# A change to a kernel

A Trainium2 kernel in raw Bass. Each change is traced through the code before it is run; then its result is given, and at the end why.

## The inputs

From the reference program:

~~~python
kernel_name = 'mk_adj_seq_d1_adj_r2_2232e3'
_drawn_inputs = setup_inputs
def setup_inputs(seed: int=0):
    np.random.seed(seed)
    _w = jnp.asarray
    def _rec_inputs():
        import jax
        import jax.numpy as jnp
        _gk = jax.random.key(seed)
        x = -0.0005207 + 1.001 * jax.random.normal(jax.random.fold_in(_gk, 1), (64, 128, 256), jnp.float32)
        _a = jax.random.bernoulli(jax.random.fold_in(_gk, 2), 0.0625, (64, 128, 128))
        _a = jnp.logical_or(_a, jnp.swapaxes(_a, -1, -2))
        _a = jnp.logical_or(_a, jnp.eye(128, dtype=bool))
        adj = _a.astype(jnp.int32)
        return (x, adj)
    x, adj = _rec_inputs()
    def _L0_gnn_setup():
        import jax, jax.numpy as jnp
        import numpy as np
        B, S, D, H = (2, 1024, 256, 8)
        HD = D // H
        EPS = 1e-05
        def _ln(x, g, b):
            mu = jnp.mean(x, axis=-1, keepdims=True)
            var = jnp.mean((x - mu) ** 2, axis=-1, keepdims=True)
            return (x - mu) * jax.lax.rsqrt(var + EPS) * g + b
        key = jax.random.key(seed)
        ks = jax.random.split(key, 16)
        x = jax.random.normal(ks[0], (B, S, D), dtype=jnp.float32)
        adj = jax.random.randint(ks[1], (B, S, S), 0, 2, dtype=jnp.int32)
        adj = adj.at[:, jnp.arange(S), jnp.arange(S)].set(1)
        edge_attr = jax.random.normal(ks[2], (B, S, S), dtype=jnp.float32)
        sc = 1.0 / np.sqrt(D)
        p = lambda k, shp: jax.random.normal(k, shp, dtype=jnp.float32) * sc
        return {'x': x, 'adj_matrix': adj, 'edge_attr_matrix': edge_attr, 'ln1_g': jnp.ones((D,)), 'ln1_b': jnp.zeros((D,)), 'ln2_g': jnp.ones((D,)), 'ln2_b': jnp.zeros((D,)), 'wq': p(ks[3], (D, D)), 'bq': jnp.zeros((D,)), 'wk': p(ks[4], (D, D)), 'bk': jnp.zeros((D,)), 'wv': p(ks[5], (D, D)), 'bv': jnp.zeros((D,)), 'wo': p(ks[6], (D, D)), 'bo': jnp.zeros((D,)), 'w1': p(ks[7], (D, 4 * D)), 'b1': jnp.zeros((4 * D,)), 'w2': p(ks[8], (4 * D, D)), 'b2': jnp.zeros((D,))}
    _L0_gnn_all = _L0_gnn_setup()
    _L0_gnn_in = {k: v for k, v in _L0_gnn_all.items() if k in ('ln1_g', 'ln1_b', 'ln2_g', 'ln2_b', 'wq', 'bq', 'wk', 'bk', 'wv', 'bv', 'wo', 'bo', 'w1', 'b1', 'w2', 'b2')}
    del _L0_gnn_all
    return {'x': x, 'adj': adj, 'L0_gnn_ln1_g': _L0_gnn_in['ln1_g'], 'L0_gnn_ln1_b': _L0_gnn_in['ln1_b'], 'L0_gnn_ln2_g': _L0_gnn_in['ln2_g'], 'L0_gnn_ln2_b': _L0_gnn_in['ln2_b'], 'L0_gnn_wq': _L0_gnn_in['wq'], 'L0_gnn_bq': _L0_gnn_in['bq'], 'L0_gnn_wk': _L0_gnn_in['wk'], 'L0_gnn_bk': _L0_gnn_in['bk'], 'L0_gnn_wv': _L0_gnn_in['wv'], 'L0_gnn_bv': _L0_gnn_in['bv'], 'L0_gnn_wo': _L0_gnn_in['wo'], 'L0_gnn_bo': _L0_gnn_in['bo'], 'L0_gnn_w1': _L0_gnn_in['w1'], 'L0_gnn_b1': _L0_gnn_in['b1'], 'L0_gnn_w2': _L0_gnn_in['w2'], 'L0_gnn_b2': _L0_gnn_in['b2']}
def setup_inputs(seed=0):
    import zlib
    import numpy as np
    out = dict(_drawn_inputs(seed))
    spreads = {'L0_gnn_ln1_g': (1.0, 0.2),
     'L0_gnn_ln1_b': (0.0, 0.1),
     'L0_gnn_ln2_g': (1.0, 0.2),
     'L0_gnn_ln2_b': (0.0, 0.1),
     'L0_gnn_bq': (0.0, 0.267),
     'L0_gnn_bk': (0.0, 0.8),
     'L0_gnn_bv': (0.0, 0.1),
     'L0_gnn_bo': (0.0, 0.1),
     'L0_gnn_b1': (0.0, 0.1),
     'L0_gnn_b2': (0.0, 0.1)}
    factors = {}
    for name, (base, spread) in spreads.items():
        noise = np.random.default_rng([zlib.crc32(name.encode()), seed]).standard_normal(out[name].shape)
        drawn = base * np.exp(spread * noise) if base else spread * noise
        out[name] = jnp.asarray(drawn.astype(out[name].dtype))
    for name, factor in factors.items():
        out[name] = (out[name] * factor).astype(out[name].dtype)
    return out
~~~

## The kernel

This version passes the check below. Parts that the changes do not touch are left out, as marked.

~~~python
from contextlib import ExitStack
import concourse.bass as bass
from concourse import mybir
ALU = mybir.AluOpType
ACT = mybir.ActivationFunctionType
F32 = mybir.dt.float32
F32R = mybir.dt.float32r
I32 = mybir.dt.int32
P = 128
D = 256
DC = D // P
NH = 8
HD = D // NH
HC = P // HD
FF = 4 * D
FC = FF // P
GG = 4
T = GG * P
HB = 4
EPS = 1e-5
SCALE = float(HD) ** -0.5
MASKED = 1e30
UNIT = 8
def gnn_layer(nc, x, adj, ln1_g, ln1_b, ln2_g, ln2_b, wq, bq, wk, bk, wv, bv, wo, bo, w1, b1, w2, b2, out):
    NG = x.shape[0] // GG
# ... lines 26 to 28 left out
    ROWS = T // UNIT
    with ExitStack() as ctx:
        def sb(name, shape, dt=F32):
            return ctx.enter_context(nc.sbuf_tensor(name, shape, dt))
        def sem(name):
            return ctx.enter_context(nc.semaphore(name))
# ... lines 35 to 52 left out
        st1 = sb("st1", [P, GG, 6])
        mv1 = sb("mv1", [P, GG, 2])
        ve1 = sb("ve1", [P, GG])
        rs1 = sb("rs1", [P, GG])
        nx = sb("nx", [P, GG, D])
        nxT_hi = sb("nxT_hi", [P, DC, T], F32R)
# ... lines 59 to 68 left out
        r_wide = sb("r_wide", [P, D])
# ... lines 70 to 87 left out
        att = ctx.enter_context(nc.psum_tensor("att", [P, 4, 512], F32))
        step = ctx.enter_context(nc.psum_tensor("step", [P, 2, 512], F32))
        mlp = ctx.enter_context(nc.psum_tensor("mlp", [P, 2, 512], F32))
# ... lines 91 to 95 left out
        s_bcol, d_bcol, s_bo, d_bo = sem("s_bcol"), sem("d_bcol"), sem("s_bo"), sem("d_bo")
        d_st1, d_mv1, p_ve1, p_rs1, d_nx = sem("d_st1"), sem("d_mv1"), sem("p_ve1"), sem("p_rs1"), sem("d_nx")
        s_nxT, a_nxT, d_nxT = sem("s_nxT"), sem("a_nxT"), sem("d_nxT")
        s_qk, a_qk, s_v, d_v = sem("s_qk"), sem("a_qk"), sem("s_v"), sem("d_v")
        d_adj, d_bias, p_xbo = sem("d_adj"), sem("d_bias"), sem("p_xbo")
        s_score, d_score, a_prob = sem("s_score"), sem("d_score"), sem("a_prob")
        s_probT, a_probT, d_probT = sem("s_probT"), sem("a_probT"), sem("d_probT")
        d_rinv, d_rwide, s_rT, a_rT = sem("d_rinv"), sem("d_rwide"), sem("s_rT"), sem("a_rT")
        s_oT, d_oT, a_oThi, d_oTlo = sem("s_oT"), sem("d_oT"), sem("a_oThi"), sem("d_oTlo")
        s_proj, d_x1, d_st2, d_mv2 = sem("s_proj"), sem("d_x1"), sem("d_st2"), sem("d_mv2")
# ... lines 106 to 109 left out
        PER = UNIT // GG
        HALF = UNIT // DC
        def wait(eng, semaphore, value):
            if not isinstance(value, int) or value > 0:
                eng.wait_ge(semaphore, value)
        def split_product(psum, w, n_from, n_to, a_hi, a_lo, k, first, last, skip=False):
            for t, (l, r) in enumerate(((lo[w], a_hi), (hi[w], a_lo), (hi[w], a_hi))):
                mm = nc.tensor.matmul(psum, l[:, k, n_from:n_to], r, start=first and t == 0, stop=last and t == 2)
            return mm
        def split_product_rows(psum, a_hi, a_lo, w, k, first, last, skip=False):
            for t, (l, r) in enumerate(((a_hi, lo[w]), (a_lo, hi[w]), (a_hi, hi[w]))):
                mm = nc.tensor.matmul(psum, l, r[:, k, :], start=first and t == 0, stop=last and t == 2,
                                      skip_group_check=skip)
            return mm
        block = ctx.enter_context(nc.Block())
        FIRST, LAST = 3, NG - 2
        def pipeline(eng, body):
            for i in range(FIRST):
                body(UNIT * i, lambda k: 0 <= i + k < NG)
            with eng.Fori(UNIT * FIRST, UNIT * LAST + 1, UNIT) as base:
                body(base, lambda k: True)
            for i in range(LAST + 1, NG + 2):
                body(UNIT * i, lambda k: 0 <= i + k < NG)
        @block.sync
        def _(sp):
            def load_x(g):
                sp.dma_start(x_in[:, :, :], xs[bass.ds(g * ROWS, T), :].rearrange("(j p) d -> p j d", p=P)).then_inc(dma_x, 16)
            def load_adj(g):
                sp.dma_start(adj_in[:, :, :], adjs[bass.ds(g * ROWS, T), :].rearrange("(j p) d -> p j d", p=P)).then_inc(dma_adj, 16)
            load_x(0)
            with nc.allow_non_contiguous_dma(reason="vectors onto partitions, once"):
                for n, vec in enumerate((ln1_g, ln1_b, ln2_g, ln2_b)):
                    sp.dma_start(ln_cols[:, n, :], vec.rearrange("(k p) -> p k", p=P)).then_inc(dma_small, 16)
                for n, vec in enumerate((bq, bk, bv, b1)):
                    k = vec.shape[0] // P
                    sp.dma_start(bias_in[:, DC * n:DC * n + k], vec.rearrange("(k p) -> p k", p=P)).then_inc(dma_small, 16)
            for dst, vec in ((bo_row, bo), (b2_row, b2)):
                sp.dma_start(dst[:, :], vec.rearrange("(a d) -> a d", a=1).to_broadcast([P, D])).then_inc(dma_small, 16)
            for n, w in (("wq", wq), ("wk", wk), ("wv", wv)):
                sp.dma_start(raw[n][:, :, :], w.rearrange("(k p) n -> p k n", p=P)).then_inc(dma_qkv, 16)
            load_adj(0)
            for n, w in (("wo", wo), ("w1", w1), ("w2", w2)):
                sp.dma_start(raw[n][:, :, :], w.rearrange("(k p) n -> p k n", p=P)).then_inc(dma_rest, 16)
            def body(base, has):
                if has(1):
                    sp.wait_ge(d_nx, base + UNIT)
                    sp.wait_ge(p_xbo, base + UNIT)
                    sp.sem_inc(sp_alone, 1)
                    load_x(base + UNIT)
                    sp.wait_ge(d_bias, base + UNIT)
                    sp.sem_inc(sp_alone, 1)
                    load_adj(base + UNIT)
                if has(-2):
                    sp.wait_ge(d_y, base - UNIT)
                    sp.sem_inc(sp_alone, 1)
                    sp.dma_start(outs[bass.ds((base - 2 * UNIT) * ROWS, T), :].rearrange("(j p) d -> p j d", p=P),
                                 y[:, :, :]).then_inc(dma_out, 16)
            pipeline(sp, body)
            sp.wait_ge(dma_out, 16 * NG)
        @block.gpsimd
        def _(pool):
            pool.memset(ident[:, :], 0.0).then_inc(p_const, 1)
            pool.memset(eps_t[:, :], EPS).then_inc(p_const, 1)
            pool.memset(mhalf[:, :], -0.5).then_inc(p_const, 1)
            pool.wait_ge(p_const, 3)
            pool.affine_select(out=ident[:, :], in_=ident[:, :], compare_op=ALU.not_equal, fill=1.0, base=0,
                               pattern=[[-1, P]], channel_multiplier=1).then_inc(p_ident, 1)
            def rstd(mv, ve, rs, js, d_mv, p_ve, p_rs, at, inc):
                j0, j1 = js
                pool.wait_ge(d_mv, at)
                pool.tensor_tensor(ve[:, j0:j1], mv[:, j0:j1, 1], eps_t[:, j0:j1], ALU.add).then_inc(p_ve, inc)
                pool.wait_ge(p_ve, at)
                pool.tensor_tensor(rs[:, j0:j1], ve[:, j0:j1], mhalf[:, j0:j1], ALU.pow).then_inc(p_rs, inc)
            def add_bo(ga, j):
                wait(pool, d_x1, ga - UNIT + PER * (j + 1))
                pool.wait_ge(dma_x, 2 * ga + 16)
                pool.tensor_tensor(x_bo[:, j, :], x_in[:, j, :], bo_row[:, :], ALU.add).then_inc(p_xbo, PER)
            def add_b2(g, j):
                pool.wait_ge(d_x1, g + PER * (j + 1))
                wait(pool, d_y, g - UNIT)
                pool.sem_inc(p_alone, 1)
                pool.tensor_tensor(x1_b2[:, bass.ds(((g // UNIT) % 2) * (GG * D) + j * D, D)], x1[:, j, :],
                                   b2_row[:, :], ALU.add).then_inc(p_x1b2, PER)
            def rstd2(g, j):
                rstd(mv2, ve2, rs2, (j, j + 1), d_mv2, p_ve2, p_rs2, g + PER * (j + 1), PER)
            rstd(mv1, ve1, rs1, (0, GG), d_mv1, p_ve1, p_rs1, UNIT, UNIT)
            pool.wait_ge(d_bo, 1)
            for j in range(GG):
                add_bo(0, j)
            def body(base, has):
                if has(-1):
                    rstd2(base - UNIT, 3)
                    if has(0):
                        add_bo(base, 3)
                    add_b2(base - UNIT, 3)
                if has(0):
                    rstd2(base, 0)
                if has(1):
                    rstd(mv1, ve1, rs1, (0, GG), d_mv1, p_ve1, p_rs1, base + 2 * UNIT, UNIT)
                    add_bo(base + UNIT, 0)
                if has(0):
                    rstd2(base, 1)
                    add_b2(base, 0)
                    add_b2(base, 1)
                if has(1):
                    add_bo(base + UNIT, 1)
                if has(0):
                    rstd2(base, 2)
                    add_b2(base, 2)
                if has(1):
                    add_bo(base + UNIT, 2)
            pipeline(pool, body)
        @block.tensor
        def _(pe):
# ... lines 224 to 227 left out
            for n, ln_b, chunks in (("wq", 1, DC), ("wk", 1, DC), ("wv", 1, DC), ("w1", 3, FC)):
                for m in range(chunks):
                    for k in range(DC):
                        mm = nc.tensor.matmul(att[:, 0, col:col + 1], raw[n][:, k, m * P:(m + 1) * P],
                                              ln_cols[:, ln_b, k:k + 1], start=(k == 0), stop=(k == DC - 1))
                    col += 1
            mm.then_inc(s_bcol, 1)
            pe.wait_ge(d_bcol, 1)
            for k in range(DC):
                mm = nc.tensor.matmul(att[:, 1, 0:D], bias_col[:, 2 * DC + k:2 * DC + k + 1].to_broadcast([P, P]),
                                      raw["wo"][:, k, :], start=(k == 0), stop=(k == DC - 1))
            mm.then_inc(s_bo, 1)
            pe.wait_ge(p_ident, 1)
            def nx_transpose(ga, k, freed=None):
                if freed is not None:
                    pe.wait_ge(a_h, freed)
                if k == 0:
                    pe.wait_ge(d_nx, ga + UNIT)
                for j in range(GG):
                    mm = nc.tensor.transpose(step[:, k, j * P:(j + 1) * P], nx[:, j, k * P:(k + 1) * P], ident[:, :])
                mm.then_inc(s_nxT, HALF)
            def project_qk(ga, m):
                if m == 0:
                    pe.wait_ge(d_nxT, ga + UNIT)
                if m >= 2:
                    pe.wait_ge(a_qk, ga + PER * (m - 1))
                w, c0 = ("wq", "wk")[m % 2], (m // 2) * P
                for k in range(DC):
                    mm = split_product(step[:, m % 2, :], w, c0, c0 + P, nxT_hi[:, k, :], nxT_lo[:, k, :], k,
                                       k == 0, k == DC - 1)
                mm.then_inc(s_qk, PER)
            def project_v(g, j):
                if j == 3:
                    pe.wait_ge(a_rT, g + PER * 2)
                to = att[:, 2 if j == 3 else 3, D:2 * D]
                for k in range(DC):
                    mm = split_product_rows(to, nxT_hi[:, k, j * P:(j + 1) * P],
                                            nxT_lo[:, k, j * P:(j + 1) * P], "wv", k, k == 0, k == DC - 1)
                mm.then_inc(s_v, PER)
            def scores(g, j):
                wait(pe, d_x1, g + PER * (j - 1))
                for hh in range(NH):
                    if j == 0 and hh % HC == 0:
                        pe.wait_ge(a_qk, g + 2 * PER * (hh // HC + 1))
                    r0 = (hh % HC) * HD
                    mm = nc.tensor.matmul(att[:, hh % 4, (hh // 4) * P:(hh // 4 + 1) * P],
                                          qT[r0:r0 + HD, hh // HC, j * P:(j + 1) * P],
                                          kT[r0:r0 + HD, hh // HC, j * P:(j + 1) * P], start=True, stop=True,
                                          tile_position=(r0, 0))
                mm.then_inc(s_score, PER)
            def prob_transpose(g, j, others):
                if others is not None:
                    pe.wait_ge(d_score, others)
                else:
                    pe.wait_ge(d_x1, g + PER * j)
                for half in range(2):
                    pe.wait_ge(a_prob, g + PER * j + half + 1)
                    for i in range(4):
                        mm = nc.tensor.transpose(att[:, half, i * P:(i + 1) * P], prob[:, j % 2, 4 * half + i, :],
                                                 ident[:, :])
                    mm.then_inc(s_probT, 1)
                pe.wait_ge(d_rwide, g + PER * (j + 1))
                for c in range(DC):
                    mm = nc.tensor.transpose(att[:, 2, c * P:(c + 1) * P], r_wide[:, c * P:(c + 1) * P], ident[:, :])
                mm.then_inc(s_rT, PER)
            def weigh_values(g, j, last_v):
                pe.wait_ge(d_v, last_v)
                pe.wait_ge(a_probT, g + PER * (j + 1))
                pe.wait_ge(d_probT, g + PER * (j + 1))
                for hh in range(NH):
                    p0 = (hh % HC) * HD
                    mm = nc.tensor.matmul(att[p0:p0 + HD, 3, (hh // HC) * P:(hh // HC + 1) * P],
                                          v[:, j, hh * HD:(hh + 1) * HD], probT[:, hh, :], start=True, stop=True,
                                          tile_position=(0, p0))
                mm.then_inc(s_oT, PER)
            def project_out(g, j):
                pe.wait_ge(a_rT, g + PER * (j + 1))
                pe.wait_ge(d_oTlo, g + PER * (j + 1))
                for k in range(DC):
                    mm = split_product_rows(att[:, 2, D:2 * D], oT_hi[:, k, :], oT_lo[:, k, :], "wo", k,
                                            k == 0, k == DC - 1)
                mm.then_inc(s_proj, PER)
            def n2_transpose(gc, k, freed):
                if freed is not None:
                    pe.wait_ge(a_h, freed)
                if k == 0:
                    pe.wait_ge(d_n2, gc + UNIT)
                for j in range(GG):
                    mm = nc.tensor.transpose(step[:, k, j * P:(j + 1) * P], n2[:, j, k * P:(k + 1) * P], ident[:, :])
                mm.then_inc(s_n2T, HALF)
            def mlp_up(gc, c, projected=None):
                if c == 0:
                    pe.wait_ge(d_n2T, gc + UNIT)
                if projected is not None:
                    pe.wait_ge(a_qk, projected)
                elif c >= 2:
                    pe.wait_ge(a_h, gc + c - 1)
                for k in range(DC):
                    mm = split_product(step[:, c % 2, :], "w1", c * P, (c + 1) * P, n2T_hi[:, k, :], n2T_lo[:, k, :], k,
                                       k == 0, k == DC - 1)
                mm.then_inc(s_up, 1)
            def mlp_down(gc, c):
                if c == 0:
                    wait(pe, d_y, gc)
                pe.wait_ge(d_hlo, gc + c + 1)
                for j in range(GG):
                    mm = split_product_rows(mlp[:, j // 2, (j % 2) * D:(j % 2 + 1) * D],
                                            h_hi[:, c % HB, j * P:(j + 1) * P], h_lo[:, c % HB, j * P:(j + 1) * P],
                                            "w2", c, c == 0 and j % 2 == 0, c == FC - 1, skip=True)
                mm.then_inc(s_down, 1)
            pe.wait_ge(d_wlo, 3)
            for k in range(DC):
                nx_transpose(0, k)
            for m in range(2 * DC):
                project_qk(0, m)
            pe.wait_ge(d_wlo, 6)
            pe.wait_ge(d_bo, 1)
            def body(base, has):
                before, ahead, two_ago = base - UNIT, base + UNIT, base - 2 * UNIT
                def after_scores(j):
                    return base + PER * (j + 1) if has(0) else None
                if has(0):
                    scores(base, 0)
                if has(-2):
                    mlp_up(two_ago, 5, base + UNIT if has(0) else None)
                    mlp_up(two_ago, 6, base + UNIT if has(0) else None)
                if has(-1):
                    prob_transpose(before, 3, after_scores(0))
                if has(-2):
                    mlp_down(two_ago, 3)
                if has(0):
                    if not has(-1):
                        pe.wait_ge(d_score, base + PER)
                    project_v(base, 0)
                if has(-1):
                    weigh_values(before, 3, base + PER if has(0) else base)
                if has(-2):
                    mlp_down(two_ago, 4)
                if has(-1):
                    project_out(before, 3)
                if has(-2):
                    mlp_up(two_ago, 7)
                if has(0):
                    if not has(-1):
                        pe.wait_ge(d_v, base + PER)
                    scores(base, 1)
                if has(-2):
                    mlp_down(two_ago, 5)
                if has(-1):
                    for k in range(DC):
                        n2_transpose(before, k, base - 2 * UNIT + 7 + k if has(-2) else None)
                if has(0):
                    prob_transpose(base, 0, after_scores(1))
                if has(-2):
                    mlp_down(two_ago, 6)
                if has(0):
                    project_v(base, 1)
                    weigh_values(base, 0, base + 2 * PER)
                if has(-2):
                    mlp_down(two_ago, 7)
                if has(-1):
                    mlp_up(before, 0)
                if has(0):
                    project_out(base, 0)
                if has(-1):
                    mlp_up(before, 1)
                if has(0):
                    scores(base, 2)
                if has(-1):
                    mlp_up(before, 2)
                    mlp_up(before, 3)
                if has(0):
                    prob_transpose(base, 1, after_scores(2))
                if has(-1):
                    mlp_down(before, 0)
                if has(0):
                    project_v(base, 3)
                    project_v(base, 2)
                    weigh_values(base, 1, base + UNIT)
                if has(-1):
                    mlp_down(before, 1)
                if has(0):
                    project_out(base, 1)
                if has(-1):
                    mlp_up(before, 4)
                if has(0):
                    scores(base, 3)
                if has(1):
                    nx_transpose(ahead, 0, before + 5 if has(-1) else None)
                    nx_transpose(ahead, 1)
                if has(-1):
                    mlp_down(before, 2)
                if has(0):
                    prob_transpose(base, 2, after_scores(3))
                if has(1):
                    project_qk(ahead, 0)
                if has(0):
                    weigh_values(base, 2, base + UNIT)
                if has(1):
                    project_qk(ahead, 1)
                if has(0):
                    project_out(base, 2)
                if has(1):
                    project_qk(ahead, 2)
                    project_qk(ahead, 3)
            pipeline(pe, body)
        @block.scalar
        def _(act):
            act.wait_ge(dma_small, 160)
            act.wait_ge(dma_qkv, 48)
            for n in ("wq", "wk", "wv"):
                for k in range(DC):
                    w = act.activation(hi[n][:, k, :], raw[n][:, k, :], ACT.Identity, scale=ln_cols[:, 0, k:k + 1])
                w.then_inc(a_whi, 1)
            act.wait_ge(dma_rest, 48)
            act.copy(hi["wo"][:, :, :], raw["wo"][:, :, :]).then_inc(a_whi, 1)
            for k in range(DC):
                w = act.activation(hi["w1"][:, k, :], raw["w1"][:, k, :], ACT.Identity, scale=ln_cols[:, 2, k:k + 1])
            w.then_inc(a_whi, 1)
            act.copy(hi["w2"][:, :, :], raw["w2"][:, :, :]).then_inc(a_whi, 1)
            def nxT_high(ga, k):
                act.wait_ge(s_nxT, ga + HALF * (k + 1))
                act.copy(nxT_hi[:, k, :], step[:, k, :]).then_inc(a_nxT, HALF)
            def qk_out(ga, m):
                act.wait_ge(s_qk, ga + PER * (m + 1))
                c = m // 2
                if m % 2 == 0:
                    i = act.activation(qT[:, c, :], step[:, 0, :], ACT.Identity, bias=bq_scaled[:, c:c + 1], scale=SCALE)
                else:
                    i = act.activation(kT[:, c, :], step[:, 1, :], ACT.Identity, bias=bias_col[:, DC + c:DC + c + 1])
                i.then_inc(a_qk, PER)
            def n2T_high(gc, k):
                act.wait_ge(s_n2T, gc + HALF * (k + 1))
                act.copy(n2T_hi[:, k, :], step[:, k, :]).then_inc(a_n2T, HALF)
            def gelu(gc, c):
                act.wait_ge(s_up, gc + c + 1)
                if c >= 2:
                    act.wait_ge(d_hlo, gc + c - 1)
                act.activation(h[:, c % 2, :], step[:, c % 2, :], ACT.Gelu,
                               bias=bias_col[:, 3 * DC + c:3 * DC + c + 1]).then_inc(a_h, 1)
            def softmax(g, j):
                for half in range(2):
                    act.wait_ge(d_score, g + PER * j + half + 1)
                    for hh in range(4 * half, 4 * half + 4):
                        i = act.activation(prob[:, j % 2, hh, :], sneg[:, hh, :], ACT.Exp, bias=mneg[:, hh:hh + 1],
                                           scale=-1.0, accum_out=lsum[:, hh:hh + 1])
                    i.then_inc(a_prob, 1)
            def probT_out(g, j):
                act.wait_ge(s_probT, g + PER * j + 1)
                act.copy(probT[:, 0:4, :], att[:, 0, :].rearrange("p (h q) -> p h q", h=4)).then_inc(a_probT, PER)
            def rT_out(g, j):
                act.wait_ge(s_rT, g + PER * (j + 1))
                act.copy(rT[:, :, :], att[:, 2, 0:D].rearrange("p (c q) -> p c q", c=DC)).then_inc(a_rT, PER)
            def oT_high(g, j):
                act.wait_ge(d_oT, g + PER * (j + 1))
                act.copy(oT_hi[:, :, :], oT[:, :, :]).then_inc(a_oThi, PER)
# ... lines 484 to 486 left out
            for m in range(2 * DC):
                qk_out(0, m)
            def body(base, has):
                before, ahead, two_ago = base - UNIT, base + UNIT, base - 2 * UNIT
                if has(0):
                    softmax(base, 0)
                if has(-1):
                    probT_out(before, 3)
                    rT_out(before, 3)
                if has(-2):
                    gelu(two_ago, 5)
                if has(-1):
                    oT_high(before, 3)
                if has(-2):
                    gelu(two_ago, 6)
                    gelu(two_ago, 7)
                if has(0):
                    softmax(base, 1)
                    probT_out(base, 0)
                if has(-1):
                    n2T_high(before, 0)
                    n2T_high(before, 1)
                if has(0):
                    rT_out(base, 0)
                    oT_high(base, 0)
                if has(-1):
                    gelu(before, 0)
                    gelu(before, 1)
                if has(0):
                    softmax(base, 2)
                    probT_out(base, 1)
                    rT_out(base, 1)
                if has(-1):
                    gelu(before, 2)
                if has(0):
                    oT_high(base, 1)
                if has(-1):
                    gelu(before, 3)
                    gelu(before, 4)
                if has(1):
                    nxT_high(ahead, 0)
                    nxT_high(ahead, 1)
                if has(0):
                    softmax(base, 3)
                    probT_out(base, 2)
                    rT_out(base, 2)
                if has(1):
                    qk_out(ahead, 0)
                if has(0):
                    oT_high(base, 2)
                if has(1):
                    qk_out(ahead, 1)
                    qk_out(ahead, 2)
                    qk_out(ahead, 3)
            pipeline(act, body)
        @block.vector
        def _(dve):
            def low(out_, full, high):
                return dve.tensor_tensor(out_, full, high.bitcast(F32), ALU.subtract)
            def ln_stats(src, st, mv, js, d_st, d_mv, at, inc):
                for j in js:
                    i = dve.bn_stats(st[:, j, :], src[:, j, :])
                i.then_inc(d_st, inc)
                dve.wait_ge(d_st, at)
                dve.sem_inc(d_alone, 1)
                for j in js:
                    i = dve.bn_aggr(mv[:, j, :], st[:, j, :])
                i.then_inc(d_mv, inc)
            def ln1_stats(ga):
                dve.wait_ge(dma_x, 2 * ga + 16)
                ln_stats(x_in, st1, mv1, range(GG), d_st1, d_mv1, ga + UNIT, UNIT)
            def ln1_apply(ga):
                dve.wait_ge(p_rs1, ga + UNIT)
                for j in range(GG):
                    i = dve.tensor_scalar(nx[:, j, :], x_in[:, j, :], mv1[:, j, 0:1], rs1[:, j:j + 1],
                                          ALU.subtract, ALU.mult)
                i.then_inc(d_nx, UNIT)
            def nxT_low(ga, k):
                dve.wait_ge(a_nxT, ga + HALF * (k + 1))
                low(nxT_lo[:, k, :], step[:, k, :], nxT_hi[:, k, :]).then_inc(d_nxT, HALF)
            def v_out(g, j):
                dve.wait_ge(s_v, g + PER * ((0, 1, 3, 2)[j] + 1))
                dve.tensor_copy(v[:, j, :], att[:, 2 if j == 3 else 3, D:2 * D]).then_inc(d_v, PER)
            def edges(ga):
                dve.wait_ge(dma_adj, 2 * ga + 16)
                dve.tensor_scalar(adj_m[:, :, :], adj_in[:, :, :], 0.0, 1.0, ALU.is_gt, ALU.subtract).then_inc(d_adj, HALF)
                dve.scalar_tensor_tensor(out=adj_e[:, :, :], in0=adj_in[:, :, :], scalar=0.1, in1=adj_in[:, :, :],
                                         op0=ALU.mult, op1=ALU.mult).then_inc(d_adj, HALF)
                dve.wait_ge(d_adj, ga + UNIT)
                dve.scalar_tensor_tensor(out=edge_bias[:, :, :], in0=adj_m[:, :, :], scalar=MASKED, in1=adj_e[:, :, :],
                                         op0=ALU.mult, op1=ALU.add).then_inc(d_bias, UNIT)
            def score_max(g, j):
                if j == 0:
                    dve.wait_ge(d_bias, g + UNIT)
                dve.wait_ge(s_score, g + PER * (j + 1))
                dve.sem_inc(d_alone, 1)
                for hh in range(NH):
                    i = dve.tensor_tensor_reduce(out=sneg[:, hh, :], in0=att[:, hh % 4, (hh // 4) * P:(hh // 4 + 1) * P],
                                                 in1=edge_bias[:, j, :], scale=-1.0, scalar=3e38, op0=ALU.add,
                                                 op1=ALU.min, accum_out=mneg[:, hh:hh + 1])
                    if hh % 4 == 3:
                        i.then_inc(d_score, 1)
            def sums_inverse(g, j):
                dve.wait_ge(a_prob, g + PER * (j + 1))
                dve.reciprocal(rinv[:, :], lsum[:, :]).then_inc(d_rinv, PER)
                dve.wait_ge(d_rinv, g + PER * (j + 1))
                dve.tensor_copy(r_wide[:, :].rearrange("p (h d) -> p h d", h=NH),
                                rinv[:, :].unsqueeze(2).to_broadcast([P, NH, HD])).then_inc(d_rwide, PER)
            def probT_out(g, j):
                dve.wait_ge(s_probT, g + PER * (j + 1))
                dve.tensor_copy(probT[:, 4:8, :], att[:, 1, :].rearrange("p (h q) -> p h q", h=4)).then_inc(d_probT, PER)
            def normalise(g, j):
                dve.wait_ge(s_oT, g + PER * (j + 1))
                dve.wait_ge(a_rT, g + PER * (j + 1))
                dve.tensor_tensor(oT[:, :, :], att[:, 3, 0:D].rearrange("p (c q) -> p c q", c=DC), rT[:, :, :],
                                  ALU.mult).then_inc(d_oT, PER)
                dve.wait_ge(a_oThi, g + PER * (j + 1))
                low(oT_lo[:, :, :], oT[:, :, :], oT_hi[:, :, :]).then_inc(d_oTlo, PER)
            def residual(g, j):
                dve.wait_ge(p_xbo, g + PER * (j + 1))
                wait(dve, p_x1b2, g - UNIT + PER * (j + 1))
                dve.wait_ge(s_proj, g + PER * (j + 1))
                dve.tensor_tensor(x1[:, j, :], att[:, 2, D:2 * D], x_bo[:, j, :], ALU.add).then_inc(d_x1, PER)
                dve.wait_ge(d_x1, g + PER * (j + 1))
                ln_stats(x1, st2, mv2, (j,), d_st2, d_mv2, g + PER * (j + 1), PER)
            def ln2_apply(g, j):
                dve.wait_ge(p_rs2, g + PER * (j + 1))
                dve.tensor_scalar(n2[:, j, :], x1[:, j, :], mv2[:, j, 0:1], rs2[:, j:j + 1], ALU.subtract,
                                  ALU.mult).then_inc(d_n2, PER)
            def n2T_low(gc, k):
                dve.wait_ge(a_n2T, gc + HALF * (k + 1))
                low(n2T_lo[:, k, :], step[:, k, :], n2T_hi[:, k, :]).then_inc(d_n2T, HALF)
            def h_split(gc, c):
                dve.wait_ge(a_h, gc + c + 1)
                if c >= HB:
                    dve.wait_ge(s_down, gc + c - HB + 1)
                dve.tensor_copy(h_hi[:, c % HB, :], h[:, c % 2, :]).then_inc(d_hhi, 1)
                dve.wait_ge(d_hhi, gc + c + 1)
                low(h_lo[:, c % HB, :], h[:, c % 2, :], h_hi[:, c % HB, :]).then_inc(d_hlo, 1)
            def y_out(gc):
                dve.wait_ge(s_down, gc + UNIT)
                dve.wait_ge(p_x1b2, gc + UNIT)
                wait(dve, dma_out, 2 * gc)
                for half in range(2):
                    resid = x1_b2[:, bass.ds(((gc // UNIT) % 2) * (GG * D) + half * 2 * D, 2 * D)]
                    dve.tensor_tensor(y[:, 2 * half:2 * half + 2, :], mlp[:, half, :].rearrange("p (j d) -> p j d", j=2),
                                      resid.rearrange("p (j d) -> p j d", j=2), ALU.add).then_inc(d_y, HALF)
            ln1_stats(0)
            dve.wait_ge(dma_small, 160)
            for m, n in enumerate(("wq", "wk", "wv")):
# ... lines 637 to 640 left out
                i.then_inc(d_wlo, 1)
            ln1_apply(0)
            dve.wait_ge(s_bcol, 1)
            dve.tensor_tensor(bias_col[:, :], att[:, 0, 0:3 * DC + FC], bias_in[:, :], ALU.add).then_inc(d_bcol, 1)
            dve.wait_ge(d_bcol, 1)
            dve.tensor_scalar(bq_scaled[:, :], bias_col[:, 0:DC], SCALE, None, ALU.mult).then_inc(d_bcol, 1)
            dve.wait_ge(s_bo, 1)
            dve.tensor_tensor(bo_row[:, :], att[:, 1, 0:D], bo_row[:, :], ALU.add).then_inc(d_bo, 1)
            for k in range(DC):
                nxT_low(0, k)
            edges(0)
            dve.wait_ge(a_whi, 4)
            low(lo["wo"][:, :, :], raw["wo"][:, :, :], hi["wo"][:, :, :]).then_inc(d_wlo, 1)
            dve.wait_ge(a_whi, 6)
            for k in range(DC):
                i = dve.scalar_tensor_tensor(out=lo["w1"][:, k, :], in0=raw["w1"][:, k, :], scalar=ln_cols[:, 2, k:k + 1],
                                             in1=hi["w1"][:, k, :].bitcast(F32), op0=ALU.mult, op1=ALU.subtract)
            i.then_inc(d_wlo, 1)
            low(lo["w2"][:, :, :], raw["w2"][:, :, :], hi["w2"][:, :, :]).then_inc(d_wlo, 1)
            def body(base, has):
                before, ahead, two_ago = base - UNIT, base + UNIT, base - 2 * UNIT
                if has(0):
                    score_max(base, 0)
                if has(-1):
                    probT_out(before, 3)
                if has(0):
                    v_out(base, 0)
                if has(-1):
                    normalise(before, 3)
                if has(-2):
                    h_split(two_ago, 5)
                if has(-1):
                    residual(before, 3)
                if has(-2):
                    h_split(two_ago, 6)
                if has(0):
                    sums_inverse(base, 0)
                if has(-1):
                    ln2_apply(before, 3)
                if has(-2):
                    h_split(two_ago, 7)
                if has(0):
                    score_max(base, 1)
                    probT_out(base, 0)
                if has(-1):
                    n2T_low(before, 0)
                    n2T_low(before, 1)
                if has(0):
                    v_out(base, 1)
                    normalise(base, 0)
                    sums_inverse(base, 1)
                    residual(base, 0)
                if has(1):
                    ln1_stats(ahead)
                if has(-1):
                    h_split(before, 0)
                if has(0):
                    ln2_apply(base, 0)
                if has(0):
                    score_max(base, 2)
                if has(-2):
                    y_out(two_ago)
                if has(0):
                    probT_out(base, 1)
                if has(-1):
                    h_split(before, 1)
                if has(0):
                    v_out(base, 3)
                    v_out(base, 2)
                    normalise(base, 1)
                if has(-1):
                    h_split(before, 2)
                if has(0):
                    residual(base, 1)
                    sums_inverse(base, 2)
                    ln2_apply(base, 1)
                if has(1):
                    ln1_apply(ahead)
                if has(0):
                    score_max(base, 3)
                if has(1):
                    nxT_low(ahead, 0)
                    nxT_low(ahead, 1)
                if has(0):
                    probT_out(base, 2)
                if has(-1):
                    h_split(before, 3)
                if has(0):
                    normalise(base, 2)
                    sums_inverse(base, 3)
                    residual(base, 2)
                if has(-1):
                    h_split(before, 4)
                if has(0):
                    ln2_apply(base, 2)
                if has(1):
                    edges(ahead)
            pipeline(dve, body)
_INS = ['x', 'adj'] + ['L0_gnn_' + n for n in ('ln1_g', 'ln1_b', 'ln2_g', 'ln2_b', 'wq', 'bq', 'wk', 'bk', 'wv', 'bv',
                                              'wo', 'bo', 'w1', 'b1', 'w2', 'b2')]
_OUTS = [((64, 128, 256), 'float32')]
def kernel(**inputs):
    import numpy as _np
    import concourse.bacc as _bacc
    from concourse import mybir as _mybir
    from concourse.bass_utils import run_bass_kernel_spmd as _run
    nc = _bacc.Bacc("TRN2", target_bir_lowering=False, num_devices=1)
    arrays, args = {}, []
    for name in _INS:
        a = _np.ascontiguousarray(inputs[name])
        arrays[f"in_{name}_dram"] = a
        args.append(nc.dram_tensor(f"in_{name}_dram", a.shape, _mybir.dt.from_np(a.dtype), kind="ExternalInput").ap())
    for i, (shape, dtype) in enumerate(_OUTS):
        dt = _mybir.dt.from_np(_np.dtype(dtype))
        args.append(nc.dram_tensor(f"out_{i}_dram", shape, dt, kind="ExternalOutput").ap())
# ... lines 756 to 760 left out
~~~

## The check

Each version is built for the chip and then run in the instruction-level simulator with its race detector on. The run must end, and the outputs must be finite and agree with the reference within bounds. A version can fail by a data race, a semaphore race, a deadlock, NaN or inf, wrong values, a read of memory that it has not written, or a refusal by the build. The simulator fills memory that was never written with NaN and refuses most reads of bytes that still belong to an earlier tile.

## Change 1, to the kernel above

~~~diff
--- before.py
+++ after.py
@@ -202,10 +202,11 @@
                     if has(0):
                         add_bo(base, 3)
                     add_b2(base - UNIT, 3)
+                if has(1):
+                    rstd(mv1, ve1, rs1, (0, GG), d_mv1, p_ve1, p_rs1, base + 2 * UNIT, UNIT)
                 if has(0):
                     rstd2(base, 0)
                 if has(1):
-                    rstd(mv1, ve1, rs1, (0, GG), d_mv1, p_ve1, p_rs1, base + 2 * UNIT, UNIT)
                     add_bo(base + UNIT, 0)
                 if has(0):
                     rstd2(base, 1)
@@ -257,9 +258,7 @@
                                        k == 0, k == DC - 1)
                 mm.then_inc(s_qk, PER)
             def project_v(g, j):
-                if j == 3:
-                    pe.wait_ge(a_rT, g + PER * 2)
-                to = att[:, 2 if j == 3 else 3, D:2 * D]
+                to = att[:, 3 if j == 3 else 2, D:2 * D]
                 for k in range(DC):
                     mm = split_product_rows(to, nxT_hi[:, k, j * P:(j + 1) * P],
                                             nxT_lo[:, k, j * P:(j + 1) * P], "wv", k, k == 0, k == DC - 1)
@@ -290,8 +289,11 @@
                 for c in range(DC):
                     mm = nc.tensor.transpose(att[:, 2, c * P:(c + 1) * P], r_wide[:, c * P:(c + 1) * P], ident[:, :])
                 mm.then_inc(s_rT, PER)
-            def weigh_values(g, j, last_v):
-                pe.wait_ge(d_v, last_v)
+            def weigh_values(g, j):
+                if j == 1:
+                    pe.wait_ge(d_v, g + 3 * PER)
+                else:
+                    pe.wait_ge(d_v, g + (PER if j == 0 else UNIT))
                 pe.wait_ge(a_probT, g + PER * (j + 1))
                 pe.wait_ge(d_probT, g + PER * (j + 1))
                 for hh in range(NH):
@@ -350,17 +352,19 @@
                     scores(base, 0)
                 if has(-2):
                     mlp_up(two_ago, 5, base + UNIT if has(0) else None)
-                    mlp_up(two_ago, 6, base + UNIT if has(0) else None)
+                    mlp_up(two_ago, 6)
                 if has(-1):
                     prob_transpose(before, 3, after_scores(0))
                 if has(-2):
                     mlp_down(two_ago, 3)
-                if has(0):
-                    if not has(-1):
+                if has(-1):
+                    weigh_values(before, 3)
+                if has(0):
+                    if has(-1):
+                        pe.wait_ge(a_rT, base)
+                    else:
                         pe.wait_ge(d_score, base + PER)
                     project_v(base, 0)
-                if has(-1):
-                    weigh_values(before, 3, base + PER if has(0) else base)
                 if has(-2):
                     mlp_down(two_ago, 4)
                 if has(-1):
@@ -381,15 +385,15 @@
                 if has(-2):
                     mlp_down(two_ago, 6)
                 if has(0):
+                    weigh_values(base, 0)
+                    pe.wait_ge(a_rT, base + PER)
                     project_v(base, 1)
-                    weigh_values(base, 0, base + 2 * PER)
                 if has(-2):
                     mlp_down(two_ago, 7)
+                if has(0):
+                    project_out(base, 0)
                 if has(-1):
                     mlp_up(before, 0)
-                if has(0):
-                    project_out(base, 0)
-                if has(-1):
                     mlp_up(before, 1)
                 if has(0):
                     scores(base, 2)
@@ -398,38 +402,38 @@
                     mlp_up(before, 3)
                 if has(0):
                     prob_transpose(base, 1, after_scores(2))
+                    project_v(base, 3)
                 if has(-1):
                     mlp_down(before, 0)
                 if has(0):
-                    project_v(base, 3)
+                    weigh_values(base, 1)
+                    pe.wait_ge(a_rT, base + 2 * PER)
                     project_v(base, 2)
-                    weigh_values(base, 1, base + UNIT)
+                if has(1):
+                    nx_transpose(ahead, 0, before + 3 if has(-1) else None)
+                    nx_transpose(ahead, 1, before + 4 if has(-1) else None)
                 if has(-1):
                     mlp_down(before, 1)
                 if has(0):
                     project_out(base, 1)
-                if has(-1):
-                    mlp_up(before, 4)
                 if has(0):
                     scores(base, 3)
                 if has(1):
-                    nx_transpose(ahead, 0, before + 5 if has(-1) else None)
-                    nx_transpose(ahead, 1)
+                    project_qk(ahead, 0)
+                    project_qk(ahead, 1)
+                if has(0):
+                    prob_transpose(base, 2, after_scores(3))
                 if has(-1):
                     mlp_down(before, 2)
                 if has(0):
-                    prob_transpose(base, 2, after_scores(3))
-                if has(1):
-                    project_qk(ahead, 0)
-                if has(0):
-                    weigh_values(base, 2, base + UNIT)
-                if has(1):
-                    project_qk(ahead, 1)
-                if has(0):
-                    project_out(base, 2)
+                    weigh_values(base, 2)
                 if has(1):
                     project_qk(ahead, 2)
                     project_qk(ahead, 3)
+                if has(0):
+                    project_out(base, 2)
+                if has(-1):
+                    mlp_up(before, 4, ahead + 3 * PER if has(1) else None)
             pipeline(pe, body)
         @block.scalar
         def _(act):
@@ -503,11 +507,11 @@
                 if has(0):
                     softmax(base, 1)
                     probT_out(base, 0)
+                    rT_out(base, 0)
                 if has(-1):
                     n2T_high(before, 0)
                     n2T_high(before, 1)
                 if has(0):
-                    rT_out(base, 0)
                     oT_high(base, 0)
                 if has(-1):
                     gelu(before, 0)
@@ -522,7 +526,6 @@
                     oT_high(base, 1)
                 if has(-1):
                     gelu(before, 3)
-                    gelu(before, 4)
                 if has(1):
                     nxT_high(ahead, 0)
                     nxT_high(ahead, 1)
@@ -532,12 +535,14 @@
                     rT_out(base, 2)
                 if has(1):
                     qk_out(ahead, 0)
+                    qk_out(ahead, 1)
                 if has(0):
                     oT_high(base, 2)
                 if has(1):
-                    qk_out(ahead, 1)
                     qk_out(ahead, 2)
                     qk_out(ahead, 3)
+                if has(-1):
+                    gelu(before, 4)
             pipeline(act, body)
         @block.vector
         def _(dve):
@@ -566,7 +571,7 @@
                 low(nxT_lo[:, k, :], step[:, k, :], nxT_hi[:, k, :]).then_inc(d_nxT, HALF)
             def v_out(g, j):
                 dve.wait_ge(s_v, g + PER * ((0, 1, 3, 2)[j] + 1))
-                dve.tensor_copy(v[:, j, :], att[:, 2 if j == 3 else 3, D:2 * D]).then_inc(d_v, PER)
+                dve.tensor_copy(v[:, j, :], att[:, 3 if j == 3 else 2, D:2 * D]).then_inc(d_v, PER)
             def edges(ga):
                 dve.wait_ge(dma_adj, 2 * ga + 16)
                 dve.tensor_scalar(adj_m[:, :, :], adj_in[:, :, :], 0.0, 1.0, ALU.is_gt, ALU.subtract).then_inc(d_adj, HALF)
@@ -600,6 +605,7 @@
                 dve.wait_ge(a_rT, g + PER * (j + 1))
                 dve.tensor_tensor(oT[:, :, :], att[:, 3, 0:D].rearrange("p (c q) -> p c q", c=DC), rT[:, :, :],
                                   ALU.mult).then_inc(d_oT, PER)
+            def oT_low(g, j):
                 dve.wait_ge(a_oThi, g + PER * (j + 1))
                 low(oT_lo[:, :, :], oT[:, :, :], oT_hi[:, :, :]).then_inc(d_oTlo, PER)
             def residual(g, j):
@@ -661,80 +667,87 @@
                 before, ahead, two_ago = base - UNIT, base + UNIT, base - 2 * UNIT
                 if has(0):
                     score_max(base, 0)
+                if has(-2):
+                    h_split(two_ago, 4)
                 if has(-1):
                     probT_out(before, 3)
+                    normalise(before, 3)
                 if has(0):
                     v_out(base, 0)
                 if has(-1):
-                    normalise(before, 3)
+                    oT_low(before, 3)
+                if has(0):
+                    sums_inverse(base, 0)
                 if has(-2):
                     h_split(two_ago, 5)
                 if has(-1):
                     residual(before, 3)
                 if has(-2):
                     h_split(two_ago, 6)
-                if has(0):
-                    sums_inverse(base, 0)
                 if has(-1):
                     ln2_apply(before, 3)
                 if has(-2):
                     h_split(two_ago, 7)
                 if has(0):
                     score_max(base, 1)
+                if has(1):
+                    ln1_stats(ahead)
+                if has(0):
                     probT_out(base, 0)
+                    normalise(base, 0)
                 if has(-1):
                     n2T_low(before, 0)
+                if has(0):
+                    v_out(base, 1)
+                    oT_low(base, 0)
+                    sums_inverse(base, 1)
+                if has(-1):
                     n2T_low(before, 1)
                 if has(0):
-                    v_out(base, 1)
-                    normalise(base, 0)
-                    sums_inverse(base, 1)
                     residual(base, 0)
-                if has(1):
-                    ln1_stats(ahead)
+                if has(-2):
+                    y_out(two_ago)
+                if has(0):
+                    ln2_apply(base, 0)
                 if has(-1):
                     h_split(before, 0)
                 if has(0):
-                    ln2_apply(base, 0)
-                if has(0):
                     score_max(base, 2)
-                if has(-2):
-                    y_out(two_ago)
+                if has(1):
+                    ln1_apply(ahead)
                 if has(0):
                     probT_out(base, 1)
+                    v_out(base, 3)
                 if has(-1):
                     h_split(before, 1)
                 if has(0):
-                    v_out(base, 3)
+                    normalise(base, 1)
                     v_out(base, 2)
-                    normalise(base, 1)
-                if has(-1):
-                    h_split(before, 2)
-                if has(0):
-                    residual(base, 1)
+                    oT_low(base, 1)
                     sums_inverse(base, 2)
-                    ln2_apply(base, 1)
-                if has(1):
-                    ln1_apply(ahead)
-                if has(0):
-                    score_max(base, 3)
                 if has(1):
                     nxT_low(ahead, 0)
                     nxT_low(ahead, 1)
                 if has(0):
+                    residual(base, 1)
+                    ln2_apply(base, 1)
+                if has(0):
+                    score_max(base, 3)
+                if has(-1):
+                    h_split(before, 2)
+                if has(0):
                     probT_out(base, 2)
+                    normalise(base, 2)
+                    oT_low(base, 2)
+                    sums_inverse(base, 3)
                 if has(-1):
                     h_split(before, 3)
                 if has(0):
-                    normalise(base, 2)
-                    sums_inverse(base, 3)
                     residual(base, 2)
-                if has(-1):
-                    h_split(before, 4)
+                if has(1):
+                    edges(ahead)
                 if has(0):
                     ln2_apply(base, 2)
-                if has(1):
-                    edges(ahead)
             pipeline(dve, body)
 _INS = ['x', 'adj'] + ['L0_gnn_' + n for n in ('ln1_g', 'ln1_b', 'ln2_g', 'ln2_b', 'wq', 'bq', 'wk', 'bk', 'wv', 'bv',
                                               'wo', 'bo', 'w1', 'b1', 'w2', 'b2')]
~~~

### Trace

1. Hunks in order.
 - Pool: `rstd(mv1, ...)` for the next group moves ahead of `rstd2(base, 0)`.
 - `project_v`/`v_out`: j=3 now uses bank att 3, the others att 2, columns D:2D. The a_rT wait leaves the helper.
 - `weigh_values`: d_v thresholds become g+2, g+6, g+8, g+8.
 - PE body: reordered. `mlp_up(two_ago, 6)` waits on a_h, `nx_transpose` waits on before+3 and before+4, and `mlp_up(before, 4, ahead + 3 * PER)` goes last.
 - ACT: `rT_out(base, 0)` is earlier, `gelu(before, 4)` is last, and `qk_out(ahead, 1)` precedes `oT_high(base, 2)`.
 - DVE: `oT_low` is split from `normalise`. The body is reordered, and h_split 4 moves to the next trip as `h_split(two_ago, 4)`.

2. Pool. At base=24, `rstd` waits for d_mv1 ≥ 40. DVE runs `ln1_stats(32)` after score_max 1 and before residual 0. It needs dma_x ≥ 80, hence SP `load_x(32)`, hence p_xbo ≥ 32 from `add_bo(24, 3)`. That add_bo needs d_x1 ≥ 24 from `residual(before, 3)`, which is earlier on DVE. The next Pool item, `rstd2(base, 0)`, needs residual 0, also later on DVE. The two orders agree. The first trip has no before-group and `add_bo(0, *)` ran in the preamble.

3. Bank 2, project_v 0. Can it meet the rT read? `pe.wait_ge(a_rT, base)` equals before+PER*4, so rT_out(before,3) has finished. The older projection in columns D: was read by residual(before,2), which `scores(base, 0)` awaits through d_x1 ≥ base-2. In trip 0 the branch waits d_score ≥ 2, which is two increments of score_max 0.

4. Does `project_out(before, 3)` overwrite v 0 in `att[:, 2, D:2 * D]` before v_out reads it? It waits on d_oTlo=base. DVE order is normalise(before,3), v_out(base,0), oT_low(before,3). The Trainium skill page on VectorE gives strict FIFO with a pipeline drain between operations, so that increment follows the copy. The same shape holds for v 1 (v_out 1, then oT_low 0, then project_out 0) and v 2 (v_out 2, then oT_low 1, then project_out 1). In trip 0 there is no project_out 3, but `pe.wait_ge(d_v, base + PER)` guards scores 1.

5. project_v 1 and 2 follow a_rT ≥ base+2 and base+4, matching rT_out 0 and 1. Their previous D: readers are residual(before,3) and residual 0, awaited by scores 1 and scores 2.

6. Bank 3. project_v 3 follows prob_transpose 1, which waited d_score ≥ base+6, so all reads by score_max 2 are over. The earlier normalise 0 precedes residual 0, awaited by scores 2. weigh_values 1 writes bank 3 while v_out 3 could be reading. v_out 3 waits s_v ≥ base+6 (table entry 2, plus 1), and weigh_values 1 waits d_v ≥ base+6, the third copy, which is v 3. It also covers v[:,1]. weigh_values 0 needs only copy one; 2 and 3 wait for all four. Normalise reads of bank 3 finish before the next bank-3 writer, since scores 2, scores 3, the next scores 0 and scores 1 wait for residuals 0, 1, 2 and 3.

7. The split of normalise. oT_low reads oT after `dve.wait_ge(a_oThi, ...)`; ACT's copy had itself waited d_oT, so the read follows the write. The next normalise comes after this oT_low in all four cases. ACT's new oT_hi write follows s_oT of the next block, issued on PE after the previous project_out. Calls exist for (before,3), 0, 1 and 2.

8. r_wide, lsum and sneg. sums_inverse 0 now sits after normalise(before,3), which waited a_rT=base, so the PE transpose of r_wide is done. sums_inverse 1, 2, 3 follow normalise 0, 1, 2. Each also precedes the next score_max, so sneg and lsum are not overwritten early. rT is overwritten only after a d_rwide that follows the earlier normalise.

9. Step banks. `nx_transpose(ahead, 0)` needs step 0 free: its last user is up 2, read by gelu 2, giving a_h=before+3. Step 1 has up 3 and gelu 3, before+4. project_qk 0 and 1 wait for d_nxT. up 4 writes step 0 after qk_out 2: a_qk=ahead+6. up 5 on the next trip writes step 1 after a_qk=base+8. up 6 has a_h ≥ gc+5, so gelu 4 has read step 0. When has(1) is false, up 4 falls back to a_h ≥ gc+3, and step 0 then last held up 2.

10. Does gelu 4 starve anything? It needs s_up gc+5 and d_hlo gc+3; h_split 2 runs after score_max 3 in the same trip. On the next trip h_split 4 needs a_h gc+5 and s_down gc+1, both already due. gelu 5 needs d_hlo gc+4 (h_split 3) and gelu 6 needs gc+5 (h_split 4, near the top). Increments stay in order 0 to 7. Trip 16 issues up 4 and gelu 4, and trip 17 issues h_split 4 to 7, up 5 to 7 and down 3 to 7, then y_out.

11. h and h_hi across groups. gelu 0 has no d_hlo wait, but up 0 waited d_n2T, which DVE gives after h_split 7. h_split 0 rewrites slot 0 after gelu 0, hence after up 0 on PE, which still follows mlp_down 7.

12. Cycle search in the middle of a trip. PE: up 2, up 3, prob_transpose 1, v 3, down 0, weigh 1, v 2, nx transposes, down 1, project_out 1, scores 3. DVE: h_split 0, score_max 2, ln1_apply, probT_out 1, v_out 3, h_split 1, normalise 1, v_out 2, oT_low 1, sums 2, nxT_low, residual 1. ACT: gelu 0, gelu 1, softmax 2, probT_out 1, rT_out 1, gelu 2, oT_high 1, gelu 3, nxT_high. gelu 3 needs h_split 1, which precedes normalise 1. nxT_low needs transposes that precede project_out 1. down 0 needs d_y=before, and y_out(two_ago) precedes score_max 2. No loop.

13. Tail of a trip. PE: qk 0, qk 1, prob_transpose 2, down 2, weigh 2, qk 2, qk 3, project_out 2, up 4. qk 2 needs qk_out 0, which follows softmax 3 and rT_out 2 on ACT. qk 3 needs qk_out 1, which precedes oT_high 2. DVE: score_max 3, h_split 2, probT_out 2, normalise 2, oT_low 2, sums 3, h_split 3, residual 2, edges. All producers precede their waits.

14. Buffers overwritten by the next group. nxT_hi changes after nx transposes, issued after the last project_v; PE matmuls complete in program order by the Trainium skill's TensorE page. qT and kT change after project_qk, which follows scores 3. n2[:,0] changes after n2T_low 1. nx changes long after its transposes. edge_bias changes after score_max 3. x1_b2 and y_out: y_out needs add_b2(two_ago,3) from the previous trip.

15. The omitted preamble lines do not intersect the changed orders. The riskiest new access is project_out into bank 2 after a v block with no d_v wait; the v_out-before-oT_low order on DVE closes it. No step left an unordered access or a cycle, and values are computed from the same operands, so the forecast is a pass.

Verdict before the run: it passes the check (chance of passing: 88 in 100).

### Result

The version passed the check.

## Why change 1 passed

A near version failed with a data race:

~~~text
RaceCondition: Single-core race (core 0)
WRITE(r_wide) without proper synchronization with prior op READ(r_wide) which is PE instruction #93, but this WRITE is only synchronized with PE instructions through #92.
Prior Instruction I-558 :  PE Matmult wait:S[d_rwide]>=2 out=[dt.float32@att_set+1024:[[2048, 128], [1, 128]]] in=[dt.float32@ident_set:[[128, 128], [1, 128]], dt.float32@r_wide_set:[[256, 128], [1, 128]]] start_tensor_calc=True stop_tensor_calc=True is_transpose=True tile_size=(128, 128) tile_position=(0, 0) 
Current Instruction I-3228 : DVE TensorCopy out=[dt.float32@r_wide_set:[[256, 128], [1, 256]]] in=[dt.float32@rinv_set:[[8, 128], [1, 8], [0, 32]]]  update:S[d_rwide]+=2
~~~

From that version to this one:

~~~diff
--- before.py
+++ after.py
@@ -672,12 +672,11 @@
                 if has(-1):
                     probT_out(before, 3)
+                    normalise(before, 3)
+                if has(0):
+                    v_out(base, 0)
+                if has(-1):
+                    oT_low(before, 3)
                 if has(0):
                     sums_inverse(base, 0)
-                if has(-1):
-                    normalise(before, 3)
-                if has(0):
-                    v_out(base, 0)
-                if has(-1):
-                    oT_low(before, 3)
                 if has(-2):
                     h_split(two_ago, 5)
@@ -696,5 +695,4 @@
                 if has(0):
                     probT_out(base, 0)
-                    sums_inverse(base, 1)
                     normalise(base, 0)
                 if has(-1):
@@ -703,4 +701,5 @@
                     v_out(base, 1)
                     oT_low(base, 0)
+                    sums_inverse(base, 1)
                 if has(-1):
                     n2T_low(before, 1)
@@ -720,5 +719,4 @@
                     probT_out(base, 1)
                     v_out(base, 3)
-                    sums_inverse(base, 2)
                 if has(-1):
                     h_split(before, 1)
@@ -727,4 +725,5 @@
                     v_out(base, 2)
                     oT_low(base, 1)
+                    sums_inverse(base, 2)
                 if has(1):
                     nxT_low(ahead, 0)
@@ -739,7 +738,7 @@
                 if has(0):
                     probT_out(base, 2)
-                    sums_inverse(base, 3)
                     normalise(base, 2)
                     oT_low(base, 2)
+                    sums_inverse(base, 3)
                 if has(-1):
                     h_split(before, 3)
~~~

The easiest place to break is `r_wide`, a single buffer. `sums_inverse(g, j)` rewrites it after waiting only for `a_prob` and its own `d_rinv`. Neither says that PE has finished the previous block's `nc.tensor.transpose(att[:, 2, c * P:(c + 1) * P], r_wide[...], ident[:, :])`.

What protects it is DVE order. `normalise` of the previous block comes first and holds DVE at `dve.wait_ge(a_rT, g + PER * (j + 1))`. ACT increments `a_rT` in `rT_out`, after waiting for `s_rT`, which the last of those transposes increments.

The near version put `sums_inverse(base, 1)` between `probT_out(base, 0)` and `normalise(base, 0)`. DVE then had only `s_probT`, set by the transposes just before the `r_wide` ones. The message fits: PE #93 waits `S[d_rwide]>=2` and writes at att+1024, which is bank 2, column 0 (2 x 512), so it is block 0's c = 0 transpose. DVE was synchronised only through #92. The write is likely the copy in `sums_inverse(base, 1)` of trip 0.

The same inversion stood for blocks 2 and 3 and, for block 0, against `normalise(before, 3)`. The starting kernel already had each `sums_inverse` after the preceding `normalise`. The rule, that a rewrite must be ordered after the other engine's read, comes from the message and the code.

On a chip. No chip run of this version is shown, and a pass in the simulator leaves that open.

The trace in hindsight. The forecast was right. Step 8 decided it: it places `sums_inverse` 0, 1, 2 and 3 after the four `normalise` calls and their a_rT wait, which is exactly what the near version lacked. Step 15 ranks `project_out` into bank 2 as riskiest instead; that access is closed as step 4 says, but the failing run concerned `r_wide`.

One attribution is false. Step 4: "page on VectorE gives strict FIFO". The strict FIFO statement is on the TensorE and PSUM pages; the VectorE page gives the drain, and warns that it is not a data-visibility fence. The order of `v_out` before `oT_low` still holds.

The recounted thresholds in steps 2 to 13 agree with the code. The pass settles the cycle searches of steps 12 and 13 for the simulator. Step 15 rested partly on left-out preamble lines.

To carry over. When operations are reordered on one engine around a single buffer that another engine reads, find the wait that proves the read finished and check that the rewrite still comes after it, even when that wait sits in a different helper.
